# A change to a kernel

A Trainium2 kernel in raw Bass. Each change is traced through the code before it is run; then its result is given, and at the end why.

## The inputs

From the reference program:

~~~python
kernel_name = 'mk_macaron_d1_jaxref_r8_663ae5'
_drawn_inputs = setup_inputs
def setup_inputs(seed: int=0):
    np.random.seed(seed)
    _w = jnp.asarray
    def _L0_attn_setup():
        import jax, jax.numpy as jnp
        import numpy as np
        import math
        DIM_EMB = 128
        DIM_QK = 128
        DIM_V = 128
        NORM_FACT = 1.0 / math.sqrt(DIM_EMB)
        key = jax.random.key(seed)
        k0, k1, k2, k3 = jax.random.split(key, 4)
        x = jax.random.normal(k0, (4, 512, DIM_EMB), dtype=jnp.float32)
        s = 1.0 / math.sqrt(DIM_EMB)
        Wq = jax.random.uniform(k1, (DIM_QK, DIM_EMB), jnp.float32, -s, s)
        Wk = jax.random.uniform(k2, (DIM_QK, DIM_EMB), jnp.float32, -s, s)
        Wv = jax.random.uniform(k3, (DIM_V, DIM_EMB), jnp.float32, -s, s)
        return {'x': x, 'Wq': Wq, 'Wk': Wk, 'Wv': Wv}
    _L0_attn_in = _L0_attn_setup()
    def _L0_ffn_setup():
        import jax, jax.numpy as jnp
        import numpy as np
        TOP_K = 8
        key = jax.random.key(seed)
        ks = jax.random.split(key, 6)
        B, S, D, F, E = (2, 128, 128, 64, 64)
        x = jax.random.normal(ks[0], (B, S, D), dtype=jnp.float32)
        centroids = jax.random.normal(ks[1], (E, D), dtype=jnp.float32) * 0.05
        expert_biases = jnp.zeros((E,), dtype=jnp.float32)
        Ws_up = jax.random.normal(ks[2], (D, F), dtype=jnp.float32) / np.sqrt(D)
        Ws_down = jax.random.normal(ks[3], (F, D), dtype=jnp.float32) / np.sqrt(F)
        W_up = jax.random.normal(ks[4], (E, D, F), dtype=jnp.float32) / np.sqrt(D)
        W_down = jax.random.normal(ks[5], (E, F, D), dtype=jnp.float32) / np.sqrt(F)
        return {'x': x, 'centroids': centroids, 'expert_biases': expert_biases, 'Ws_up': Ws_up, 'Ws_down': Ws_down, 'W_up': W_up, 'W_down': W_down}
    _L0_ffn_in = _L0_ffn_setup()
    _d = {'L0_attn_x': _L0_attn_in['x'], 'L0_attn_Wq': _L0_attn_in['Wq'], 'L0_attn_Wk': _L0_attn_in['Wk'], 'L0_attn_Wv': _L0_attn_in['Wv'], 'L0_ffn_centroids': _L0_ffn_in['centroids'], 'L0_ffn_expert_biases': _L0_ffn_in['expert_biases'], 'L0_ffn_Ws_up': _L0_ffn_in['Ws_up'], 'L0_ffn_Ws_down': _L0_ffn_in['Ws_down'], 'L0_ffn_W_up': _L0_ffn_in['W_up'], 'L0_ffn_W_down': _L0_ffn_in['W_down']}
    _x0 = _d['L0_attn_x']
    _d['L0_attn_x'] = jax.random.normal(jax.random.fold_in(jax.random.key(seed), 1), (1, 2048, 128), dtype=_x0.dtype)
    del _x0
    return _d
def setup_inputs(seed=0):
    import zlib
    import numpy as np
    out = dict(_drawn_inputs(seed))
    spreads = {'L0_ffn_expert_biases': (0.0, 0.1)}
    factors = {}
    for name, (base, spread) in spreads.items():
        noise = np.random.default_rng([zlib.crc32(name.encode()), seed]).standard_normal(out[name].shape)
        drawn = base * np.exp(spread * noise) if base else spread * noise
        out[name] = jnp.asarray(drawn.astype(out[name].dtype))
    for name, factor in factors.items():
        out[name] = (out[name] * factor).astype(out[name].dtype)
    return out
~~~

## The kernel

This version passes the check below. Parts that the changes do not touch are left out, as marked.

~~~python
import itertools
from contextlib import ExitStack
import concourse.bass as bass
from concourse import mybir
F32 = mybir.dt.float32
F32R = mybir.dt.float32r
ALU = mybir.AluOpType
ACT = mybir.ActivationFunctionType
AX = mybir.AxisListType.X
P = 128
CH = 512
TPC = CH // P
EPS = 1e-5
TOP = 8
LAG = 4
NG, NGP = 3, 5
NH = 4
NB = 6
EARLY = 6
STORE = 30
GT = 2
PRE = 3
FIRST = 12
LEADS = (4, 2)
WARM = 5
T_XT, T_AFF = 12, 13
SHARE = (0, 0, 1, 7)
LOWEST = -3.4e38
TINY = 1e-15
def macaron_kernel(nc, x_d, wup_d, wdn_d, wsup_d, wsdn_d, cent_d, bias_d, wq_d, wk_d, wv_d, gates_d, out_d):
    T, D = x_d.shape
    E = cent_d.shape[1]
    F = wsup_d.shape[1]
    assert D == P and 2 * F == P and 2 * E == P and T % CH == 0
    NT = T // P
    NCH = T // CH
    PAIRS = E // 2
    UNITS = PAIRS + 1
    NQ = NT // GT
    GW = GT * P
    KB = T // CH
    NORM = 1.0 / float(D) ** 0.5
    NR = 14
    WP = 8
    PW = E * F // WP
    x_v = x_d.rearrange("(c p t) d -> p c t d", p=P, t=TPC)
    out_v = out_d.rearrange("(c p t) d -> p c t d", p=P, t=TPC)
    with ExitStack() as ctx:
        def sb(name, shape, dt=F32, stack=ctx):
            return stack.enter_context(nc.sbuf_tensor(name, shape, dt))
        def sem(name):
            return ctx.enter_context(nc.semaphore(name))
# ... lines 53 to 70 left out
        SM = E + F + 2 * D
# ... lines 72 to 80 left out
        LOADED = E + F + D
# ... lines 82 to 85 left out
        rec = sb("rec", [P, TPC, E])
# ... lines 87 to 97 left out
        biased_a, aff_a = sb("biased_a", [P, TPC, E], F32, ffn), sb("aff_a", [P, TPC, E], F32, ffn)
# ... lines 99 to 104 left out
        xnT, xn = [xnT_a, xnT_b], [xn_a, xn_b]
        biased, aff = [biased_a, biased_b], [aff_a, aff_b]
        pT = [sb("pT_hi", [P, 2, NT, GW], F32R), sb("pT_lo", [P, 2, NT, GW], F32R)]
        prow = sb("prow", [P, T])
# ... lines 109 to 113 left out
        bank = [ctx.enter_context(nc.psum_tensor(f"bank{i}", [P, CH], F32)) for i in range(4)]
        lrow = ctx.enter_context(nc.psum_tensor("lrow", [P, 4 * CH], F32))
        hid = [lrow[:, i * CH:(i + 1) * CH] for i in range(NH)]
        gate = [bank[3][:, :], bank[1][:, :]]
        yacc = [bank[0], bank[1]]
        mp, mq = bank[2], bank[3]
        tb, ob = [bank[2], bank[3]], [bank[0], bank[1]]
        s_x = [sem(f"x_in{c}") for c in range(NCH)]
        s_x0b = sem("x_in0_second_half")
        s_small, s_value, s_qk, s_bias = sem("small_in"), sem("value_in"), sem("qk_in"), sem("bias_in")
        s_eps, s_zero = sem("eps_made"), sem("cw_zeroed")
        j_out, j_aff, j_silu, j_hi, j_lo = (sem("shared_" + n) for n in ("and_aff", "aff_copied", "silu", "hi", "lo"))
        s_pad = sem("wsdn_pad_zeroed")
        f_xT, f_hi, f_lo, f_bias = (sem("first_" + n) for n in ("xT", "hi", "lo", "biased"))
        s_raw = [sem(f"raw_in{i}") for i in range(NR)]
        s_out = sem("out_stored")
        s_pool = sem("pool_step")
        s_id, s_spread = sem("ident_made"), sem("spread_made")
        s_wh, s_wl = sem("small_hi_made"), sem("small_lo_made")
        s_whi = sem("weight_piece_hi")
        s_w = sem("weight_piece_split")
        s_sel = sem("sel_piece_made")
        s_gates, s_gout = sem("gates_copied"), sem("gates_stored")
        s_wide = [sem(f"gates_spread{i}") for i in range(NB)]
        s_hid, s_gate = sem("hidden_ready"), sem("gate_ready")
# ... lines 139 to 141 left out
        s_dve = sem("dve_step")
        p_st, p_rs, p_xn, p_xT, p_hi, p_lo = (sem("p_" + n) for n in ("stats", "rstd", "xn", "xT", "hi", "lo"))
        p_aff, p_affs, p_bias, p_max, p_sil, p_top, p_w, p_inv, p_cw, p_cwT, p_cwr = (
            sem("p_" + n) for n in ("aff", "aff_read", "biased", "max", "sil", "top", "w", "inv", "cw", "cwT", "cwT_read"))
        z_y, z_yT, z_x = (sem("z_" + n) for n in ("y", "yT", "x"))
        e_y, e_yT, e_x, e_st, e_rs, e_xn, e_xT, e_hi, e_lo = (
# ... lines 148 to 155 left out
        def chunk(parts, c):
            return [a[:, c * CH:(c + 1) * CH] for a in parts]
        def proj_bank(c):
            return bank[0][:, :] if c == NCH - 1 else mq[:, :]
        def values(c, h):
            return v[h][:, c * TPC:(c + 1) * TPC, :]
        def early_unit(u, n):
            return n % NCH == 0 and 1 <= u <= EARLY
        def nth_gated(u, n):
            return n * PAIRS + u
        def nth_spread(u, n):
            return n // NCH * EARLY + u - 1
        def landed(u, n):
            slot, last = (nth_gated(u, n) - 1) % NB, nth_gated(u, n) - 1
            return sum(not early_unit(w % PAIRS + 1, w // PAIRS) for w in range(slot, last + 1, NB))
        def slot_of(u, n):
            return (nth_gated(u, n) - 1) % NB
        def place(u, n):
            return n * PAIRS + u + n // NCH
        def unit_at(U):
            f, at = divmod(U, NCH * PAIRS + 1)
            return ((at - 1) % PAIRS + 1, f * NCH + (at - 1) // PAIRS) if at else (0, f * NCH)
        def before(u, n):
            return unit_at(place(u, n) - 1)
        def joint(n):
            return n - n // NCH
        def on_pool(U):
            u, n = unit_at(U)
            return u % 3 != 0 and (u < UNITS - 1 or n % NCH < NCH - 1) and (n > 0 or u > EARLY)
        def lows(U, pool):
            return sum(on_pool(w) == pool for w in range(U + 1))
        def wait_low(eng, U):
            pool = on_pool(U)
            eng.wait_ge(s_glop if pool else s_glo, lows(U, pool))
        def flat(t):
            return t[:, :, :].rearrange("p t d -> p (t d)")
        def gated_at(U):
            if on_pool(U):
                return gated[:, (lows(U, True) - 1) % NG, :]
            return hid[U % NH]
        def low_part(eng, U):
            m = P if unit_at(U)[0] else F
            eng.wait_ge(s_ghi, U + 1)
            return eng.tensor_tensor(gpart[1][0:m, U % NGP, :], gated_at(U)[0:m, :],
                                     gpart[0][0:m, U % NGP, :].bitcast(F32), ALU.subtract)
        def wait_hid_free(eng, U):
            if on_pool(U):
                eng.wait_ge(s_gated, nth_gated(*unit_at(U)))
            else:
                wait_low(eng, U)
        def piece(k, part):
            w = (wup[part], flat(wdn[part]))[k % 2]
            return w[:, (k // 2) * PW:(k // 2 + 1) * PW]
        block = ctx.enter_context(nc.Block())
        @block.sync
        def _(sp):
            def load_x(c):
                sp.dma_start(x[:, c * TPC:(c + 1) * TPC, :], x_v[:, c, :, :]).then_inc(s_x[c], 16)
# ... lines 214 to 217 left out
            def load_piece(k):
                if k >= NR:
                    sp.wait_ge(s_w, k - NR + 1)
                src = (wup_d, wdn_d)[k % 2][:, (k // 2) * PW:(k // 2 + 1) * PW]
                sp.dma_start(raw[:, k % NR, :], src).then_inc(s_raw[k % NR], 16)
# ... lines 223 to 226 left out
            def store_gates(n):
                sp.wait_ge(s_gates, n + 1)
                sp.dma_start(gates_d[n], gates[:, :]).then_inc(s_gout, 16)
            for n in range(2 * NCH):
# ... lines 231 to 256 left out
        def _(pool):
            steps = [0]
            def link(ins):
                steps[0] += 1
                ins.then_inc(s_pool, 1)
                pool.wait_ge(s_pool, steps[0])
            def rstd(k, n, stats, done):
                pool.wait_ge(stats, n + 1)
                ve, y = (rs[:, k, i, :] for i in range(2))
                link(nc.gpsimd.tensor_scalar(ve, mv[:, k, :, 1], EPS, None, ALU.add))
                nc.gpsimd.tensor_tensor(y, ve, mhalf[:, :], ALU.pow).then_inc(done, 1)
            def piece_lo(k):
                pool.wait_ge(s_whi, k + 1)
                nc.gpsimd.tensor_tensor(piece(k, 1), raw[:, k % NR, :], piece(k, 0).bitcast(F32), ALU.subtract).then_inc(s_w, 1)
            def weights(n):
                pool.wait_ge(p_top, n + 1)
                nc.gpsimd.tensor_tensor(rec[:, :, :], rec[:, :, :], sil[:, :, :], ALU.mult).then_inc(p_w, 1)
            def normed_weights(n):
                pool.wait_ge(p_inv, n + 1)
                inv = wsum[:, 1, :].unsqueeze(2).to_broadcast([P, TPC, E])
                nc.gpsimd.tensor_tensor(cw2[:, :, 0:E], rec[:, :, :], inv, ALU.mult).then_inc(p_cw, 1)
            def value_parts(c):
                pool.wait_ge(e_xn, TPC * (c + 1))
                nc.gpsimd.tensor_copy(values(c, 0), xn2[:, :, :]).then_inc(e_vhi, 1)
                pool.wait_ge(e_vhi, c + 1)
                nc.gpsimd.tensor_tensor(values(c, 1), xn2[:, :, :], values(c, 0).bitcast(F32), ALU.subtract).then_inc(e_v, 1)
            nc.gpsimd.memset(eps[:, 0:1], EPS).then_inc(s_eps, 1)
# ... lines 284 to 291 left out
            for f in range(2):
                for c in range(NCH):
# ... lines 294 to 299 left out
                    for u in range(min(c, 1), UNITS):
                        if on_pool(place(u, n)):
                            low_part(nc.gpsimd, place(u, n)).then_inc(s_glop, 1)
                        if n == 0 and u % 2 == 0 and PRE + u // 2 < 2 * WP:
                            piece_lo(PRE + u // 2)
                        if c + 1 < NCH:
                            if u == 3:
                                rstd(0, n + 1, p_st, p_rs)
                            if u == 18:
                                weights(n + 1)
                            if u == 21:
                                normed_weights(n + 1)
                        if f == 0 and c and u == 14:
                            rstd(1, c - 1, e_st, e_rs)
                        if f == 0 and c and u == 24:
                            value_parts(c - 1)
                if f == 0:
                    value_parts(NCH - 1)
        @block.scalar
        def _(act):
            def silu_unit(u, n):
                U = place(u, n)
                m = P if u else F
                act.wait_ge(s_hid, U + 1)
                dst = hid[U % NH]
                if early_unit(u, n):
                    if nth_gated(u, n) > NB:
                        act.wait_ge(s_gated, nth_gated(u, n) - NB)
                    dst = wide[:, slot_of(u, n), :]
                nc.scalar.activation(dst[0:m, :], hid[U % NH][0:m, :], ACT.Silu).then_inc(s_silu, 1)
            def hi_unit(u, n):
                U = place(u, n)
                m = P if u else F
                if u:
                    act.wait_ge(s_gated, nth_gated(u, n))
                else:
                    act.wait_ge(s_silu, U + 1)
                if U >= NGP:
                    act.wait_ge(s_down, U - NGP + 1)
                nc.scalar.copy(gpart[0][0:m, U % NGP, :], gated_at(U)[0:m, :]).then_inc(s_ghi, 1)
            def pro_hi(n):
                act.wait_ge(p_xT, n + 1)
                nc.scalar.copy(xnT[n // NCH][0][:, n % 2, :], mp[:, :]).then_inc(p_hi, 1)
            def joint_aff(n):
                act.wait_ge(j_out, joint(n))
                nc.scalar.copy(affT[:, :], mq[0:E, :]).then_inc(j_aff, 1)
            def joint_silu(n):
                nc.scalar.activation(mq[E:P, :], mq[E:P, :], ACT.Silu).then_inc(j_silu, 1)
            def joint_hi(n):
                act.wait_ge(j_silu, joint(n))
                nc.scalar.copy(shared[E:P, :], mq[E:P, :]).then_inc(j_hi, 1)
            def pro_sil(n):
                if n == NCH:
                    act.wait_ge(p_affs, n)
                else:
                    act.wait_ge(p_bias, n)
                dst = flat(sil) if n == NCH else mp[:, 0:TPC * E]
                nc.scalar.activation(dst, flat(aff[n // NCH]), ACT.Silu).then_inc(p_sil, 1)
            def pro_cwT(n):
                act.wait_ge(p_cwT, n + 1)
                if n % NCH == 0:
                    nc.scalar.copy(cwT[:, :], mp[:, :]).then_inc(p_cwr, 1)
                if n:
                    act.wait_ge(s_gout, 16 * n)
                nc.scalar.copy(gates[:, :], mp[0:E, :]).then_inc(s_gates, 1)
            def epi_y(n):
                act.wait_ge(s_down, place(PAIRS, n) + 1)
                if n:
                    act.wait_ge(e_yT, n)
                nc.scalar.mul(yT[:, :], yacc[n % 2][:, :], 0.5).then_inc(e_y, 1)
            def last_rms():
                nc.scalar.activation(eps[:, 4:5], eps[:, 0:1], ACT.Sqrt)
                act.wait_ge(e_st, NCH)
                nc.scalar.activation(rs[:, 1, 0, :], mv[:, 1, :, 1], ACT.Sqrt, bias=eps[:, 0:1]).then_inc(e_rs, 1)
                nc.scalar.activation(eps[:, 5:6], eps[:, 0:1], ACT.Exp)
            def epi_hi(c):
                act.wait_ge(e_xT, c + 1)
                nc.scalar.copy(chunk(kT, c)[0], mq[:, :]).then_inc(e_hi, 1)
            def epi_proj_hi(c):
                act.wait_ge(e_pr, c + 1)
                nc.scalar.copy(chunk(qT, c)[0], proj_bank(c)).then_inc(e_prhi, 1)
            def turned_hi():
                act.wait_ge(w_T, 1)
                nc.scalar.copy(qT[0][:, 0:2 * D], bank[1][:, 0:2 * D]).then_inc(w_hi, 1)
            def qk_hi():
                act.wait_ge(w_A, 1)
                nc.scalar.copy(wqk[0], bank[1][:, 2 * D:3 * D]).then_inc(w_Ahi, 1)
            def piece_hi(k):
                act.wait_ge(s_raw[k % NR], 16 * (k // NR + 1))
                nc.scalar.copy(piece(k, 0), raw[:, k % NR, :]).then_inc(s_whi, 1)
            def make_sel():
                cols = spread[:, 0:2 * EARLY].bitcast(F32).rearrange("p (i e) -> p i e", e=2)
                nc.scalar.copy(sel[:, :, :, :], cols.unsqueeze(3).to_broadcast([P, EARLY, 2, F])).then_inc(s_sel, 1)
            def first_hi(h):
                act.wait_ge((f_xT, p_xT)[h], 1)
                nc.scalar.copy(xnT[0][0][:, 0, h * GW:(h + 1) * GW], (mp, mq)[h][:, 0:GW]).then_inc((f_hi, p_hi)[h], 1)
            act.dma_start(x[:, 2:TPC, :], x_v[:, 0, GT:TPC, :]).then_inc(s_x0b, 16)
            act.dma_start(rawd[0:F, :], wsdn_d).then_inc(s_value, 16)
# ... lines 398 to 406 left out
            for f in range(2):
                for c in range(NCH):
# ... lines 409 to 430 left out
                    for u in range(min(c, 1), UNITS):
# ... lines 432 to 444 left out
                            if u == 14:
                                joint_hi(n + 1)
                            if u == 16:
                                pro_sil(n + 1)
                            if u == 25:
                                pro_cwT(n + 1)
                        if c:
                            if u == 5:
                                epi_y(n - 1)
                            if f == 0 and u == 23:
                                epi_hi(c - 1)
                            if f == 0 and u == 27:
                                epi_proj_hi(c - 1)
                        if n == 0 and u == 13:
                            turned_hi()
                        if n == 0 and u == 19:
                            qk_hi()
                    if c == NCH - 1:
                        hi_unit(UNITS - 1, n)
                        if f == 0:
                            epi_y(n)
                            last_rms()
                            epi_hi(c)
                if f == 1:
                    act.wait_ge(s_down, place(PAIRS, 2 * NCH - 1) + 1)
                    act.wait_ge(e_yT, 2 * NCH - 1)
                    for h in range(2):
                        half = slice(h * GW, (h + 1) * GW)
                        nc.scalar.mul(yT[:, half], yacc[1][:, half], 0.5).then_inc(z_y, 1)
                    act.wait_ge(z_x, 2)
                    act.dma_start(out_v[:, NCH - 1, GT:TPC, :], x[:, NT - GT:NT, :]).then_inc(s_out, 16)
                    act.wait_ge(s_out, 16 * (NCH + 1))
                if f == 0:
                    def exp_bank(t, j):
                        if j == 0:
                            act.wait_ge(a_mx, t + 1)
                        if t:
                            act.wait_ge(a_t, KB * (t - 1) + j + 1)
                        nc.scalar.activation(prow[:, j * CH:(j + 1) * CH], lrow[:, j * CH:(j + 1) * CH], ACT.Exp,
                                             bias=nmax[:, t % 2:t % 2 + 1], accum_out=psums[:, t, j:j + 1]).then_inc(a_exp, 1)
                    def turn_hi(t, q):
                        act.wait_ge(a_t, 4 * t + q + 1)
                        if t // GT >= 2 and t % GT == 0 and q == 0:
                            act.wait_ge(a_o, t // GT - 1)
                        nc.scalar.copy(pT[0][:, t // GT % 2, 4 * q:4 * q + 4, t % GT * P:(t % GT + 1) * P],
                                       tb[q % 2][:, :].rearrange("p (k n) -> p k n", n=P)).then_inc(a_thi, 1)
                    def o_copy(g):
                        act.wait_ge(a_o, g + 1)
                        if g:
                            act.wait_ge(a_oT, g)
                        nc.scalar.copy(oT[0][:, :], ob[g % 2][:, 0:GW]).then_inc(a_oc, 1)
# ... lines 496 to 518 left out
        def _(dve):
            steps = [0]
            def link(ins):
                steps[0] += 1
                ins.then_inc(s_dve, 1)
                dve.wait_ge(s_dve, steps[0])
            def gate_unit(u, n):
                U = place(u, n)
# ... lines 527 to 539 left out
            def lo_unit(u, n):
                if not on_pool(place(u, n)):
                    low_part(nc.vector, place(u, n)).then_inc(s_glo, 1)
            def raw_stats(k, c, tiles):
                for i in tiles:
                    ins = nc.vector.bn_stats(stat[:, k, i, :], x[:, c * TPC + i, :])
                return ins
            def stats(k, c, done, tiles=range(TPC)):
                link(raw_stats(k, c, tiles))
                for i in range(TPC):
                    ins = nc.vector.bn_aggr(mv[:, k, i, :], stat[:, k, i, :])
                ins.then_inc(done, 1)
            def newton(k, ve, t, r):
                y = rs[:, k, 1, :]
                link(nc.vector.tensor_tensor(t, y, ve, ALU.mult))
                link(nc.vector.scalar_tensor_tensor(out=t, in0=t, scalar=-0.5, in1=y, op0=ALU.mult, op1=ALU.mult))
                link(nc.vector.scalar_tensor_tensor(out=r, in0=t, scalar=1.5, in1=y, op0=ALU.add, op1=ALU.mult))
            def normed(k, n, c, dst, ready, done, tiles):
                ve, t, r = (mp[:, TPC * E + (3 * k + i) * TPC:TPC * E + (3 * k + i + 1) * TPC] for i in range(3))
                if 0 in tiles:
                    dve.wait_ge(ready, n + 1)
                    dve.wait_ge(s_gates, n if k == 0 else n + 2)
                    link(nc.vector.tensor_scalar(ve, mv[:, k, :, 1], EPS, None, ALU.add))
                    newton(k, ve, t, r)
                for i in tiles:
                    nc.vector.scalar_tensor_tensor(out=dst[:, i, :], in0=x[:, c * TPC + i, :], scalar=mv[:, k, i, 0:1],
                                                   in1=r[:, i:i + 1].to_broadcast([P, D]), op0=ALU.subtract,
                                                   op1=ALU.mult).then_inc(done, 1)
            def attention_normed():
                dve.wait_ge(p_rs, NCH + 1)
                newton(0, *(rs[:, 0, i, :] for i in (0, 2, 3)))
                for i in range(TPC):
                    nc.vector.tensor_scalar(xn[1][:, i, :], x[:, i, :], mv[:, 0, i, 0:1],
                                            rs[:, 0, 3, i:i + 1], ALU.subtract, ALU.mult).then_inc(p_xn, 1)
            def last_normed():
                dve.wait_ge(e_rs, NCH)
                link(nc.vector.reciprocal(rs[:, 1, 3, :], rs[:, 1, 0, :]))
                for i in range(TPC):
                    nc.vector.tensor_scalar(xn2[:, i, :], x[:, NT - TPC + i, :], mv[:, 1, i, 0:1],
                                            rs[:, 1, 3, i:i + 1], ALU.subtract, ALU.mult).then_inc(e_xn, 1)
            def pro_lo(n):
                dve.wait_ge(p_hi, n + 1)
                hi, lo = (a[:, n % 2, :] for a in xnT[n // NCH])
                nc.vector.tensor_tensor(lo, mp[:, :], hi.bitcast(F32), ALU.subtract).then_inc(p_lo, 1)
            def joint_lo(n):
                dve.wait_ge(j_hi, joint(n))
                nc.vector.tensor_tensor(shared[0:F, :], mq[F:P, :], shared[F:P, :].bitcast(F32), ALU.subtract).then_inc(j_lo, 1)
            def bc(ap):
                return ap.unsqueeze(1).to_broadcast([P, TPC, E])
            def pro_aff(n, step):
                f = n // NCH
                ps = mp[:, 0:TPC * E].rearrange("p (t e) -> p t e", e=E)
                if step == 0:
                    dve.wait_ge(p_aff, n + 1)
                    link(nc.vector.tensor_scalar(rec[:, :, :], ps, 0.0, 2 * TINY, ALU.is_ge, ALU.mult))
                    nc.vector.scalar_tensor_tensor(out=aff[f][:, :, :], in0=ps, scalar=TINY, in1=rec[:, :, :],
                                                   op0=ALU.subtract, op1=ALU.add).then_inc(p_affs, 1)
                else:
                    nc.vector.tensor_tensor(biased[f][:, :, :], ps, bc(bias[:, :]), ALU.add).then_inc(p_bias, 1)
            def pro_top(n, step):
                b = biased[n // NCH]
                if step == 0:
                    dve.wait_ge(p_affs, n)
                    nc.vector.reciprocal(rec[:, :, :], aff[n // NCH][:, :, :])
                if step == 1:
                    dve.wait_ge(p_bias, n)
                    for i in range(TPC):
                        ins = nc.vector.max(top[:, i, :], b[:, i, :])
                    ins.then_inc(p_max, 1)
                if step == 2:
                    dve.wait_ge(p_max, n + 1)
                    for i in range(TPC):
                        ins = nc.vector.match_replace(rest[:, i, :], top[:, i, :], b[:, i, :], LOWEST)
                    link(ins)
                    if n == NCH:
                        out = other = rec[:, :, :]
                    else:
                        dve.wait_ge(p_sil, n + 1)
                        out, other = sil[:, :, :], mp[:, 0:TPC * E].rearrange("p (t e) -> p t e", e=E)
                    nc.vector.scalar_tensor_tensor(out=out, in0=rest[:, :, :], scalar=LOWEST, in1=other,
                                                   op0=ALU.is_equal, op1=ALU.mult).then_inc(p_top, 1)
            def first_normed():
                dve.wait_ge(p_rs, 1)
                link(nc.vector.reciprocal(rs[:, 0, 3, :], rs[:, 0, 0, :]))
                for i in range(TPC):
                    nc.vector.tensor_scalar(xn[0][:, i, :], x[:, i, :], mv[:, 0, i, 0:1],
                                            rs[:, 0, 3, i:i + 1], ALU.subtract, ALU.mult).then_inc(p_xn, 1)
            def first_lo(h):
                dve.wait_ge((f_hi, p_hi)[h], 1)
                hi, lo = (a[:, 0, h * GW:(h + 1) * GW] for a in xnT[0])
                nc.vector.tensor_tensor(lo, (mp, mq)[h][:, 0:GW], hi.bitcast(F32), ALU.subtract).then_inc((f_lo, p_lo)[h], 1)
            def first_top():
                b = biased[0]
# ... lines 633 to 644 left out
            def first_chosen():
                dve.wait_ge(p_sil, 1)
                dve.wait_ge(p_top, 1)
                nc.vector.scalar_tensor_tensor(out=rec[:, :, :], in0=rest[:, :, :], scalar=LOWEST, in1=sil[:, :, :],
                                               op0=ALU.is_equal, op1=ALU.mult).then_inc(p_w, 1)
            def chosen(n):
                dve.wait_ge(p_sil, n + 1)
                dve.wait_ge(p_top, n + 1)
                nc.vector.tensor_tensor(rec[:, :, :], rec[:, :, :], sil[:, :, :], ALU.mult).then_inc(p_w, 1)
            def first_weights(n):
                pro_sum(n)
                dve.wait_ge(p_inv, n + 1)
                inv = wsum[:, 1, :].unsqueeze(2).to_broadcast([P, TPC, E])
                few = 2 * EARLY
                nc.vector.tensor_tensor(rest[:, :, 0:few].bitcast(F32R), rec[:, :, 0:few], inv[:, :, 0:few], ALU.mult)
                link(nc.vector.tensor_tensor(cw2[:, :, 0:E], rec[:, :, :], inv, ALU.mult))
                nc.vector.tensor_tensor(cw2[:, :, E:E + few], cw2[:, :, 0:few], rest[:, :, 0:few], ALU.subtract).then_inc(p_cw, 1)
            def pro_sum(n):
                dve.wait_ge(p_w, n + 1)
                total = (mp if n else bank[0])[:, TPC * E:TPC * E + TPC] if n != NCH else wsum[:, 0, :]
                link(nc.vector.tensor_reduce(total, rec[:, :, :], AX, ALU.add))
                link(nc.vector.tensor_scalar(wsum[:, 0, :], total, 1e-8, None, ALU.add))
                nc.vector.reciprocal(wsum[:, 1, :], wsum[:, 0, :]).then_inc(p_inv, 1)
            def epi_x(n, c):
                dve.wait_ge(e_yT, n + 1)
                nc.vector.tensor_tensor(x[:, c * TPC:(c + 1) * TPC, :], x[:, c * TPC:(c + 1) * TPC, :],
                                        mq[:, :].rearrange("p (t d) -> p t d", d=D), ALU.add).then_inc(e_x, 1)
            def epi_lo(c):
                dve.wait_ge(e_hi, c + 1)
                hi, lo = chunk(kT, c)
                nc.vector.tensor_tensor(lo, mq[:, :], hi.bitcast(F32), ALU.subtract).then_inc(e_lo, 1)
            def epi_proj_lo(c):
                dve.wait_ge(e_prhi, c + 1)
                hi, lo = chunk(qT, c)
                nc.vector.tensor_tensor(lo, proj_bank(c), hi.bitcast(F32), ALU.subtract).then_inc(e_prlo, 1)
            def turned_lo():
                dve.wait_ge(w_hi, 1)
                nc.vector.tensor_tensor(qT[1][:, 0:2 * D], bank[1][:, 0:2 * D], qT[0][:, 0:2 * D].bitcast(F32), ALU.subtract).then_inc(w_lo, 1)
            def qk_lo():
                dve.wait_ge(w_Ahi, 1)
                nc.vector.tensor_tensor(wqk[1], bank[1][:, 2 * D:3 * D], wqk[0].bitcast(F32), ALU.subtract).then_inc(w_Alo, 1)
            def epi_stats(c):
                dve.wait_ge(e_x, c + 1)
                stats(1, c, e_st)
            def max_bank(t, j):
                dve.wait_ge(a_l, KB * t + j + 1)
                return nc.vector.reduce_max(pmax[:, j:j + 1], lrow[:, j * CH:(j + 1) * CH], AX)
            def row_max(t):
                if t >= 2:
                    dve.wait_ge(a_exp, KB * (t - 1))
                nc.vector.tensor_reduce(nmax[:, t % 2:t % 2 + 1], pmax[:, :], AX, ALU.max, negate=True).then_inc(a_mx, 1)
# ... lines 696 to 701 left out
            for f in range(2):
                for c in range(NCH):
# ... lines 704 to 707 left out
                            def pad_lo():
                                dve.wait_ge(s_pad, 1)
                                nc.vector.tensor_tensor(wsdn_pad[F:P, :], rawd[F:P, :], wsdn[0][F:P, :].bitcast(F32),
                                                        ALU.subtract).then_inc(s_wl, 1)
                            def small_lo(k, parts, whole, lo, hi):
                                dve.wait_ge(s_wh, k + 1)
                                nc.vector.tensor_tensor(parts[1][:, lo:hi], whole[:, lo:hi], parts[0][:, lo:hi].bitcast(F32),
                                                        ALU.subtract).then_inc(s_wl, 1)
# ... lines 716 to 726 left out
                    for u in range(min(c, 1), UNITS):
                        gate_unit(u, n)
                        if c or u > 1 - f:
                            lo_unit(*before(u, n))
                        if c + 1 < NCH:
# ... lines 732 to 738 left out
                                normed(0, n + 1, c + 1, xn[f], p_rs, p_xn, (0, 1))
                            if u == 6:
                                normed(0, n + 1, c + 1, xn[f], p_rs, p_xn, (2, 3))
                            if u == 9:
                                pro_lo(n + 1)
                            if u == 13:
                                pro_aff(n + 1, 0)
                            if u == 14:
                                pro_aff(n + 1, 1)
                            if u == 15:
                                pro_top(n + 1, 0)
                                joint_lo(n + 1)
                            if u == 16:
                                pro_top(n + 1, 1)
                            if u == 17:
                                pro_top(n + 1, 2)
                            if u == 20:
                                pro_sum(n + 1)
                        if c:
                            if u == 9:
                                epi_x(n - 1, c - 1)
                            if f == 0:
                                if u == 10:
                                    epi_stats(c - 1)
                                if u == 17:
                                    if c > 1:
                                        dve.wait_ge(e_v, c - 1)
                                    normed(1, c - 1, c - 1, xn2, e_rs, e_xn, (0, 1))
                                if u == 18:
                                    normed(1, c - 1, c - 1, xn2, e_rs, e_xn, (2, 3))
                                if u == 23:
                                    epi_lo(c - 1)
                                if u == 27:
                                    epi_proj_lo(c - 1)
                        if n == 0 and u == 14:
                            turned_lo()
                        if n == 0 and u == 20:
                            qk_lo()
                    if c == NCH - 1:
                        lo_unit(UNITS - 1, n)
                        if f == 1:
                            for h in range(2):
                                dve.wait_ge(z_yT, h + 1)
                                half = x[:, NT - TPC + h * GT:NT - TPC + (h + 1) * GT, :]
                                nc.vector.tensor_tensor(half, half, (mq, mp)[h][:, 0:GW].rearrange("p (t d) -> p t d", d=D),
                                                        ALU.add).then_inc(z_x, 1)
                        if f == 0:
# ... lines 786 to 796 left out
                    def turn_lo(t, q):
                        if t == 0 and q == 0:
                            dve.wait_ge(e_v, NCH)
                        dve.wait_ge(a_thi, 4 * t + q + 1)
                        at = (slice(None), t // GT % 2, slice(4 * q, 4 * q + 4), slice(t % GT * P, (t % GT + 1) * P))
                        nc.vector.tensor_tensor(pT[1][at], tb[q % 2][:, :].rearrange("p (k n) -> p k n", n=P),
                                                pT[0][at].bitcast(F32), ALU.subtract).then_inc(a_tlo, 1)
                    def inverse(g):
                        link(nc.vector.tensor_reduce(pinv[:, g % 2, :, 0], psums[:, GT * g:GT * (g + 1), :], AX, ALU.add))
                        link(nc.vector.reciprocal(pinv[:, g % 2, :, 1], pinv[:, g % 2, :, 0]))
                        link(nc.vector.tensor_scalar(pinv[:, g % 2, :, 0], pinv[:, g % 2, :, 1], NORM, None, ALU.mult))
                    def lo_o(g):
                        dve.wait_ge(a_oc, g + 1)
                        if g:
                            dve.wait_ge(a_oT, g)
                        nc.vector.tensor_tensor(oT[1][:, :], ob[g % 2][:, 0:GW], oT[0][:, :].bitcast(F32), ALU.subtract).then_inc(a_ol, 1)
                    def add_o(g):
                        dve.wait_ge(a_oT, g + 1)
                        inverse(g)
                        for i in range(GT):
                            ins = nc.vector.scalar_tensor_tensor(
                                out=x[:, GT * g + i, :], in0=ob[g % 2][:, GW + i * P:GW + (i + 1) * P],
                                scalar=pinv[:, g % 2, i, 0:1], in1=x[:, GT * g + i, :], op0=ALU.mult, op1=ALU.add)
                        ins.then_inc(a_x, 1)
# ... lines 821 to 858 left out
        def _(pe):
            def product(out, a, b):
                nc.tensor.matmul(out, a[0], b[1], start=True, stop=False)
                nc.tensor.matmul(out, a[1], b[0], start=False, stop=False)
                return nc.tensor.matmul(out, a[0], b[0], start=False, stop=True)
            def up(u, n):
                U = place(u, n)
                if n == 0 and u and (u - 1) % (PAIRS // WP) == 0:
                    pe.wait_ge(s_w, 2 * ((u - 1) // (PAIRS // WP)) + 1)
                if U >= NH:
                    wait_hid_free(pe, U - NH)
                w = [a[:, (u - 1) * P:u * P] for a in wup] if u else wsup
                product(hid[U % NH][0:P if u else F, :], w, [a[:, n % 2, :] for a in xnT[n // NCH]]).then_inc(s_hid, 1)
            def spread_gate(u, n):
                if early_unit(u, n):
                    if u > 2:
                        pe.wait_ge(s_gated, nth_gated(u - 2, n))
                    if u == 1:
                        pe.wait_ge(s_sel, n // NCH + 1)
                        if n:
                            pe.wait_ge(a_tlo, 4 * NT)
                    if u == 2 and n:
                        pe.wait_ge(a_x, NQ)
                    one = sel[:, u - 1, :, :].rearrange("p e f -> p (e f)")
                    nc.tensor.matmul(gate[(u + 1) % 2], one, cwT[:, :], start=True, stop=True).then_inc(s_gate, 1)
            def down(u, n):
                U = place(u, n)
# ... lines 886 to 895 left out
                nc.tensor.matmul(y, w[1], g[0], start=False, stop=False)
                nc.tensor.matmul(y, w[0], g[0], start=False, stop=(u == UNITS - 1)).then_inc(s_down, 1)
            def joint_product(n):
                pe.wait_ge(p_lo, n + 1)
                if n % NCH > 1:
                    pe.wait_ge(e_x, n - 1)
                else:
                    pe.wait_ge(s_gated, (n - 1) * PAIRS + EARLY)
                product(mq[:, :], [s[:, 0:E + F] for s in small], [a[:, n % 2, :] for a in xnT[n // NCH]]).then_inc(j_out, 1)
            def joint_turn(n):
                pe.wait_ge(j_aff, joint(n))
                for i in range(TPC):
                    ins = nc.tensor.transpose(mp[:, i * E:(i + 1) * E], affT[:, i * P:(i + 1) * P], ident[0:E, 0:E])
                ins.then_inc(p_aff, 1)
            def joint_down(n):
                if n == 1:
                    pe.wait_ge(w_Alo, 1)
                    pe.wait_ge(s_wl, 4)
                if n % NCH >= 2:
                    pe.wait_ge(e_y, n - 1)
                pe.wait_ge(j_lo, joint(n))
                y = yacc[n % 2][:, :]
                nc.tensor.matmul(y, wsdn_pad[:, :], shared[:, :], start=True, stop=False)
                nc.tensor.matmul(y, wsdn[0][:, :], shared[:, :], start=False, stop=False)
            def turn(src, ps, done):
                for i in range(TPC):
                    ins = nc.tensor.transpose(ps[:, i * P:(i + 1) * P], src[:, i * P:(i + 1) * P], ident[:, :])
                ins.then_inc(done, 1)
            def turn_tiles(src, ps, ready, n, done):
                for i in range(TPC):
                    pe.wait_ge(ready, TPC * n + i + 1)
                    ins = nc.tensor.transpose(ps[:, i * P:(i + 1) * P], src[:, i, :], ident[:, :])
                ins.then_inc(done, 1)
            def pro_xT(n):
                if n:
                    pe.wait_ge(s_gates, n)
                if n % NCH:
                    pe.wait_ge(p_xn, TPC * (n + 1))
                turn_tiles(xn[n // NCH], mp, p_xn, n, p_xT)
            def pro_aff(n):
                pe.wait_ge(p_lo, n + 1)
                for i in range(TPC):
                    ins = product(mp[:, i * E:(i + 1) * E], [a[:, n % 2, i * P:(i + 1) * P] for a in xnT[n // NCH]], cen)
                ins.then_inc(p_aff, 1)
            def pro_cw(n):
                pe.wait_ge(p_cw, n + 1)
                if n % NCH == 0:
                    turn(flat(cw2), mp, p_cwT)
                else:
                    for i in range(TPC):
                        ins = nc.tensor.transpose(mp[0:E, i * P:(i + 1) * P], cw2[:, i, 0:E], ident[:, :])
                    ins.then_inc(p_cwT, 1)
            def epi_yT(n):
                pe.wait_ge(e_y, n + 1)
                pe.wait_ge(j_lo, joint(n + 1))
                if 0 < n < NCH:
                    pe.wait_ge(e_prlo, n)
                elif n == 0:
                    pe.wait_ge(s_gated, EARLY)
                else:
                    pe.wait_ge(e_x, n)
                turn(yT, mq, e_yT)
            def epi_xT(c):
                pe.wait_ge(j_lo, min(c + 2, NCH - 1))
                turn_tiles(xn2, mq, e_xn, c, e_xT)
            def epi_proj(c):
                pe.wait_ge(e_lo, c + 1)
                product(proj_bank(c), wqk, chunk(kT, c)).then_inc(e_pr, 1)
            def turn_weights():
                pe.wait_ge(s_qk, 16 * 2)
                pe.wait_ge(s_gated, EARLY)
                for i in range(2):
                    ins = nc.tensor.transpose(bank[1][:, i * D:(i + 1) * D], raw_qk[:, i * D:(i + 1) * D], ident[:, :])
                ins.then_inc(w_T, 1)
            def qk_weights():
                pe.wait_ge(w_lo, 1)
                product(bank[1][:, 2 * D:3 * D], wqT, wkT).then_inc(w_A, 1)
            def keep_warm(times):
                for _ in range(times):
                    nc.tensor.matmul(bank[0][:, 0:GW], ident[:, :], ident[:, :].unsqueeze(1).to_broadcast([P, GW // P, P]),
                                     start=True, stop=True)
            def logits(t, j):
                if t:
                    pe.wait_ge(a_exp, KB * (t - 1) + j + 1)
                product(lrow[:, j * CH:(j + 1) * CH], [a[:, t * P:(t + 1) * P] for a in qT],
                        [a[:, j * CH:(j + 1) * CH] for a in kT]).then_inc(a_l, 1)
            def first_xT():
                for i in range(TPC):
                    h, at = i // GT, i % GT * P
                    pe.wait_ge(p_xn, i + 1)
                    ins = nc.tensor.transpose((mp, mq)[h][:, at:at + P], xn[0][:, i, :], ident[:, :])
                    if i % GT == GT - 1:
                        ins.then_inc((f_xT, p_xT)[h], 1)
            def first_aff():
                pe.wait_ge(s_wl, 1)
                for i in range(TPC):
                    pe.wait_ge((f_lo, p_lo)[i // GT], 1)
                    ins = product(bank[0][:, i * E:(i + 1) * E], [a[:, 0, i * P:(i + 1) * P] for a in xnT[0]], cen)
                ins.then_inc(p_aff, 1)
            def stay_awake(times):
                for _ in range(times):
                    nc.tensor.matmul(bank[1][:, 0:GW], ident[:, :], ident[:, :].unsqueeze(1).to_broadcast([P, GW // P, P]),
                                     start=True, stop=True)
            pe.wait_ge(s_id, 1)
            stay_awake(WARM)
            for f in range(2):
                for c in range(NCH):
# ... lines 1003 to 1014 left out
                    for u in range(min(c, 1), UNITS):
# ... lines 1016 to 1022 left out
                        if n or u != 3:
                            spread_gate(u, n)
                        if u > LAG or u == LAG and c == 0:
                            down(u - LAG, n)
                        elif c:
# ... lines 1028 to 1034 left out
                                joint_product(n + 1)
                            if u == 13:
                                joint_turn(n + 1)
                            if u == 24:
                                pro_cw(n + 1)
                        if c:
                            if u == 8:
                                epi_yT(n - 1)
                            if f == 0:
                                if u == 22:
                                    epi_xT(c - 1)
                                if u == 26:
                                    epi_proj(c - 1)
                        if n == 0 and u == 12:
                            turn_weights()
                        if n == 0 and u == 18:
                            qk_weights()
                    if c == NCH - 1:
                        for u in range(UNITS - LAG, UNITS):
                            down(u, n)
                        if f == 0:
# ... lines 1056 to 1058 left out
                        if f == 1:
                            pe.wait_ge(e_x, 2 * NCH - 1)
                            for h in range(2):
                                pe.wait_ge(z_y, h + 1)
                                for i in range(GT):
                                    at = (h * GT + i) * P
                                    ins = nc.tensor.transpose((mq, mp)[h][:, i * P:(i + 1) * P], yT[:, at:at + P], ident[:, :])
                                ins.then_inc(z_yT, 1)
                        if f == 0:
# ... lines 1068 to 1077 left out
                    def turn_p(t, q):
                        pe.wait_ge(a_exp, KB * t + q + 1)
                        if 4 * t + q >= 2:
                            pe.wait_ge(a_tlo, 4 * t + q - 1)
                        if q == 0 and t == T_XT:
                            pe.wait_ge(p_lo, NCH + 1)
                        if q == 0 and t == T_AFF:
                            pe.wait_ge(p_bias, NCH)
                        turn(prow[:, q * CH:(q + 1) * CH], tb[q % 2], a_t)
# ... lines 1087 to 1102 left out
                    def turn_o(g):
                        pe.wait_ge(a_ol, g + 1)
                        for i in range(GT):
                            ins = product(ob[g % 2][:, GW + i * D:GW + (i + 1) * D],
                                          [a[:, i * P:(i + 1) * P] for a in oT], wv)
                        ins.then_inc(a_oT, 1)
# ... lines 1109 to 1140 left out
def kernel(L0_attn_x, L0_attn_Wq, L0_attn_Wk, L0_attn_Wv, L0_ffn_centroids, L0_ffn_expert_biases,
# ... lines 1142 to 1163 left out
    args = [nc.dram_tensor("in_" + n, a.shape, mybir.dt.from_np(a.dtype), kind="ExternalInput").ap() for n, a in arrays.items()]
    gates = nc.dram_tensor("gates_dram", (2 * (b * s // CH), e, CH), F32, kind="Internal").ap()
    out = nc.dram_tensor("out_dram", (b * s, d), F32, kind="ExternalOutput").ap()
# ... lines 1167 to 1170 left out
~~~

## The check

Each version is built for the chip and then run in the instruction-level simulator with its race detector on. The run must end, and the outputs must be finite and agree with the reference within bounds. A version can fail by a data race, a semaphore race, a deadlock, NaN or inf, wrong values, a read of memory that it has not written, or a refusal by the build. The simulator fills memory that was never written with NaN and refuses most reads of bytes that still belong to an earlier tile. The race detector takes semaphore waits and drains, with what follows from them, as order. Queue order serves between TensorE's matmuls and transposes, except in the row-tile case below; on another engine it does not order a compute instruction's write after an earlier compute instruction's read, whatever the distance. It also counts as data races, when nothing orders them, two engines on one PSUM bank and 32-partition quadrant, reads included; two matmuls from different row tiles of one tiling mode into one bank and quadrant; and two Pool instructions in which different Q7 cores both read or both write the same 16 partitions, the cores being counted from each operand's start partition. A wait on an engine's compute instruction covers its earlier compute instructions. Most reads of SBUF or PSUM bytes last written under another tensor's name are refused, padding included.

## Change 1, to the kernel above

~~~diff
--- before.py
+++ after.py
@@ -123,6 +123,7 @@
         s_small, s_value, s_qk, s_bias = sem("small_in"), sem("value_in"), sem("qk_in"), sem("bias_in")
         s_eps, s_zero = sem("eps_made"), sem("cw_zeroed")
         j_out, j_aff, j_silu, j_hi, j_lo = (sem("shared_" + n) for n in ("and_aff", "aff_copied", "silu", "hi", "lo"))
+        p_rec = sem("p_reciprocal")
         s_pad = sem("wsdn_pad_zeroed")
         f_xT, f_hi, f_lo, f_bias = (sem("first_" + n) for n in ("xT", "hi", "lo", "biased"))
         s_raw = [sem(f"raw_in{i}") for i in range(NR)]
@@ -181,7 +182,9 @@
             return n - n // NCH
         def on_pool(U):
             u, n = unit_at(U)
-            return u % 3 != 0 and (u < UNITS - 1 or n % NCH < NCH - 1) and (n > 0 or u > EARLY)
+            if n == 0 and u < 25:
+                return u > EARLY and u % 2 == 1
+            return u == 15 or u % 3 != 0 and (u < UNITS - 1 or n % NCH < NCH - 1)
         def lows(U, pool):
             return sum(on_pool(w) == pool for w in range(U + 1))
         def wait_low(eng, U):
@@ -269,6 +272,7 @@
                 pool.wait_ge(s_whi, k + 1)
                 nc.gpsimd.tensor_tensor(piece(k, 1), raw[:, k % NR, :], piece(k, 0).bitcast(F32), ALU.subtract).then_inc(s_w, 1)
             def weights(n):
+                pool.wait_ge(p_rec, 2 * joint(n))
                 pool.wait_ge(p_top, n + 1)
                 nc.gpsimd.tensor_tensor(rec[:, :, :], rec[:, :, :], sil[:, :, :], ALU.mult).then_inc(p_w, 1)
             def normed_weights(n):
@@ -309,9 +313,9 @@
                                 weights(n + 1)
                             if u == 21:
                                 normed_weights(n + 1)
-                        if f == 0 and c and u == 14:
+                        if f == 0 and c and u == 12:
                             rstd(1, c - 1, e_st, e_rs)
-                        if f == 0 and c and u == 24:
+                        if f == 0 and c and u == 27:
                             value_parts(c - 1)
                 if f == 0:
                     value_parts(NCH - 1)
@@ -451,9 +455,9 @@
                         if c:
                             if u == 5:
                                 epi_y(n - 1)
-                            if f == 0 and u == 23:
+                            if f == 0 and u == 27:
                                 epi_hi(c - 1)
-                            if f == 0 and u == 27:
+                            if f == 0 and u == 31:
                                 epi_proj_hi(c - 1)
                         if n == 0 and u == 13:
                             turned_hi()
@@ -555,10 +559,11 @@
                 link(nc.vector.scalar_tensor_tensor(out=t, in0=t, scalar=-0.5, in1=y, op0=ALU.mult, op1=ALU.mult))
                 link(nc.vector.scalar_tensor_tensor(out=r, in0=t, scalar=1.5, in1=y, op0=ALU.add, op1=ALU.mult))
             def normed(k, n, c, dst, ready, done, tiles):
-                ve, t, r = (mp[:, TPC * E + (3 * k + i) * TPC:TPC * E + (3 * k + i + 1) * TPC] for i in range(3))
+                free = yacc[n % 2] if k else mp
+                ve, t, r = (free[:, TPC * E + i * TPC:TPC * E + (i + 1) * TPC] for i in range(3))
                 if 0 in tiles:
                     dve.wait_ge(ready, n + 1)
-                    dve.wait_ge(s_gates, n if k == 0 else n + 2)
+                    dve.wait_ge(e_y if k else s_gates, n + k)
                     link(nc.vector.tensor_scalar(ve, mv[:, k, :, 1], EPS, None, ALU.add))
                     newton(k, ve, t, r)
                 for i in tiles:
@@ -596,6 +601,10 @@
                                                    op0=ALU.subtract, op1=ALU.add).then_inc(p_affs, 1)
                 else:
                     nc.vector.tensor_tensor(biased[f][:, :, :], ps, bc(bias[:, :]), ALU.add).then_inc(p_bias, 1)
+            def reciprocal(n, half):
+                dve.wait_ge(p_affs, n)
+                some = slice(half * GT, (half + 1) * GT)
+                nc.vector.reciprocal(rec[:, some, :], aff[n // NCH][:, some, :]).then_inc(p_rec, 1)
             def pro_top(n, step):
                 b = biased[n // NCH]
                 if step == 0:
@@ -745,8 +754,10 @@
                                 pro_aff(n + 1, 0)
                             if u == 14:
                                 pro_aff(n + 1, 1)
+                                reciprocal(n + 1, 0)
                             if u == 15:
-                                pro_top(n + 1, 0)
+                                reciprocal(n + 1, 1)
+                            if u == 24:
                                 joint_lo(n + 1)
                             if u == 16:
                                 pro_top(n + 1, 1)
@@ -760,15 +771,15 @@
                             if f == 0:
                                 if u == 10:
                                     epi_stats(c - 1)
-                                if u == 17:
+                                if u == 20:
                                     if c > 1:
                                         dve.wait_ge(e_v, c - 1)
                                     normed(1, c - 1, c - 1, xn2, e_rs, e_xn, (0, 1))
-                                if u == 18:
+                                if u == 21:
                                     normed(1, c - 1, c - 1, xn2, e_rs, e_xn, (2, 3))
-                                if u == 23:
+                                if u == 27:
                                     epi_lo(c - 1)
-                                if u == 27:
+                                if u == 32:
                                     epi_proj_lo(c - 1)
                         if n == 0 and u == 14:
                             turned_lo()
@@ -1041,9 +1052,9 @@
                             if u == 8:
                                 epi_yT(n - 1)
                             if f == 0:
-                                if u == 22:
+                                if u == 26:
                                     epi_xT(c - 1)
-                                if u == 26:
+                                if u == 30:
                                     epi_proj(c - 1)
                         if n == 0 and u == 12:
                             turn_weights()
~~~

### Trace

1. Hunks in order.
 - New semaphore `p_rec`.
 - `on_pool`: new split of low parts between Pool and Vector; touches `s_glo`/`s_glop` counts, `gated` slots, `hid` reuse.
 - Pool `weights` gains a `p_rec` wait; `rstd(1,..)` 14→12; `value_parts` 24→27.
 - Scalar: `epi_hi` 23→27, `epi_proj_hi` 27→31.
 - `normed`: k=1 scratch goes from `mp` to `yacc[n % 2]`, wait from `s_gates` to `e_y`.
 - `reciprocal(n, half)` replaces the call `pro_top(n + 1, 0)`; `joint_lo` 15→24; `normed(1,..)` 17/18→20/21; `epi_lo` 23→27; `epi_proj_lo` 27→32.
 - PE: `epi_xT` 22→26, `epi_proj` 26→30.

2. Constants: T=2048, NCH=4, PAIRS=32, UNITS=33, so u reaches 32 and `epi_proj_lo` at 32 still runs in chunks 1, 2 and 3.

3. `p_rec`. Increments are two per call pair, for n+1 in {1,2,3,5,6,7}, all from Vector. The wait is `2 * joint(n)`: n=1 gives 2, n=3 gives 6, n=5 gives 8 (5-1=4), n=7 gives 12. Totals at those points are 2, 6, 8, 12. One engine raises it, in order, so no foreign increment can meet a wait. Vector needs nothing from `weights` before u=20, so u=14/15 are reached.

4. `rec`. `pro_aff(n,0)` writes it, then reads it after a `link`, raising `p_affs`. `reciprocal` waits `p_affs >= n` (n=0 raises none there), so both halves overwrite after that read. The older reader is Pool's `normed_weights(n-1)`. It raises `p_cw`, PE waits that in `pro_cw`, and later raises `p_aff`, which `pro_aff` waits. The two halves are disjoint and read `aff`, fully written. Pool reads all of `rec` after both increments. Legal: SBUF to SBUF on Vector.

5. Scratch in `yacc`. Chunk c=1 calls n=0: bank0, columns 256 to 267; c=2 calls n=1: bank1; c=3 calls n=2: bank0. Active accumulation in chunk c is `yacc[c % 2]`, the other bank. The last reader of the borrowed bank is Scalar's `epi_y(c-1)` at u=5, and `dve.wait_ge(e_y, n + 1)` gives e_y>=c. `epi_y` itself waited for `s_down` of the previous chunk's last unit, so no PE write is pending there. Every scratch value is written before it is read. For k=0 the offset `TPC*E + i*TPC` equals the old one with k=0.

6. Who writes the borrowed bank next? `joint_down(n+1)` writes `yacc[(c+1) % 2]`, the same bank. Its e_y wait would not order the Vector reads, but `pe.wait_ge(j_lo, joint(n))` does: `joint_lo(n+1)` now runs at u=24, after `normed` at 20 and 21, and a wait on it covers earlier Vector instructions. For c=1: `joint_lo(2)`, before `joint_down(2)` into bank0. For c=2: `joint_lo(3)`, before bank1. For c=3 bank0 is later `proj_bank(3)` behind `e_lo`, and PE has already waited for `e_xn` in `epi_xT(2)` at u=26, which also covers a `keep_warm` in the tail.

7. Does the late `joint_lo` deadlock PE? The call site of `joint_down` is left out. For n=1 it waits `w_Alo`, raised by Vector at u=20 of chunk 0, because bank1 holds the weight product until then; the printed `down(u - LAG, n)` from u=5 needs the group opened. So the printed lines place it around the chunk start, after u=24 of the previous chunk. `epi_yT` waits `joint(n+1)` at u=8 of the next chunk, already reached. `epi_xT(c-1)` at u=26 waits min(c+1,3): c=1 needs 2, raised at Vector u=24 of that chunk; c=3 needs 3, raised earlier. Vector at 24 needs only PE work through about unit 24. No cycle.

8. Bank3 (`mq`) in its longer hold. From u=15 to u=24 it carries the joint product. `epi_xT` at 26 waits `j_lo`. In chunk 0 no `epi_xT` exists and `epi_yT(0)` waits j_lo>=1. In f=1 the next writer is `epi_yT`, same wait. `shared[F:P]` is next overwritten at u=14 of the following chunk, after `joint_down` as before.

9. Moved epilogue chain: PE 26 → Scalar 27 → Vector 27 → PE 30 (`e_lo`) → Scalar 31 (`e_pr`) → Vector 32 (`e_prhi`). PE at 30 wants Vector iteration 27, which wants `up(27)`, issued. A PE wait for the hid of unit 27 belongs to `up(31)`, whose low part is in Vector iteration 28, after `epi_lo`. Then `epi_yT(1)` waits e_prlo>=1, given at c=1 u=32; the tail `epi_yT(3)` waits 3, given at c=3 u=32. `mq` is safe between.

10. Pool moves. `rstd(1)` at 12 waits `e_st`, raised at Vector 10; the earlier readers of `rs[:,1]` precede that on Vector. `value_parts` at 27 waits e_xn>=4c, raised at 21. Vector's next overwrite of `xn2`, u=20 of the next chunk, waits e_v>=c-1, which is then met. PE's earlier read of `xn2` is covered through `e_xT`, `e_hi` and `epi_lo`.

11. Removed `s_gates` wait: did anything lean on it? `mp` is written by `pro_sum` after `p_w`, itself behind `p_top` and `p_sil`. `pro_cw` waits `p_cw`, which follows `p_inv`. The chain on `mp` stands without it.

12. `on_pool`. Chunk 0: pool units 7,9,...,23, then 25,26,28,29,31,32. Other chunks add 15, so 13 to 17 run consecutively on Pool with NG=3. Counts come from `lows`, used alike by producer and waiter; u=0 is never on Pool. Unit 16 takes unit 13's slot. The slot wait lies in the left-out part of `gate_unit`; the rest of the slot logic is index-generic. Could a wait there cycle? Pool's low 13 needs `s_ghi` of 13, which needs gate 13 and PE's `down` of unit 8; Pool's preceding job waits Vector u=10. Weights at 18 wait Vector 17, which needs at most low 14. `pro_sum` at 20 waits Pool 18, needing high part 17 and, in chunk 0, `piece_hi(12)`. No cycle. `hid` reuse follows `wait_hid_free` with either branch.

13. Weight pieces in chunk 0: Pool still makes piece 3+u/2 at even u, ending at u=24. `up(21)` wants s_w>=11, given at Pool u=16 at the latest, while Pool carries fewer lows. Now-Vector lows such as 8 and 10 wait `s_ghi` of the preceding unit, which Scalar reaches.

14. Operand rules for the new PSUM scratch: each Vector instruction has one PSUM input (`ve`, `t` or `r`) with `rs` or `x` in SBUF, all F32. One extra semaphore; the total cannot be formed fully but the visible ones are under the 256 on the core, of which some are reserved.

15. Weighing: the riskiest new access is Vector's scratch in the idle y bank. It is opened by the `e_y` wait and closed by `pe.wait_ge(j_lo, joint(n))` together with `joint_lo` at u=24 for c=1 and c=2, and by PE's `e_xn` wait for c=3. The residual doubt is the hidden slot wait in `gate_unit` and the hidden call of `joint_down`. The forecast is a pass.

Verdict before the run: it passes the check (chance of passing: 84 in 100).

### Result

The version passed the check. It also gave the right result on a Trainium2 chip.

## Why change 1 passed

A near version failed with a data race:

~~~text
RaceCondition: Single-core race (core 0)
READ(aff_a) without proper synchronization with prior op WRITE(aff_a) which is DVE instruction #78, but this READ is only synchronized with DVE instructions through #77.
Prior Instruction I-3247 : DVE TensorScalarPtr wait:S[dve_step]>=11 out=[dt.float32@aff_a_set:[[256, 128], [1, 256]]] in=[dt.float32@bank2_set:[[512, 128], [1, 256]], 0.000000000000001, dt.float32@rec_set:[[256, 128], [1, 256]]] op0=AluOpType.subtract reverse0=False op1=AluOpType.add reverse1=False apply_transpose=False is_tensor_scalar_addr=False is_scalar_tensor_tensor=True is_tensor_tensor_scan=False negate_second_output=False  update:S[p_aff_read]++1
[cut]
~~~

From that version to this one:

~~~diff
--- before.py
+++ after.py
@@ -273,4 +273,5 @@
                 nc.gpsimd.tensor_tensor(piece(k, 1), raw[:, k % NR, :], piece(k, 0).bitcast(F32), ALU.subtract).then_inc(s_w, 1)
             def weights(n):
+                pool.wait_ge(p_rec, 2 * joint(n))
                 pool.wait_ge(p_top, n + 1)
                 nc.gpsimd.tensor_tensor(rec[:, :, :], rec[:, :, :], sil[:, :, :], ALU.mult).then_inc(p_w, 1)
@@ -559,8 +560,9 @@
                 link(nc.vector.scalar_tensor_tensor(out=r, in0=t, scalar=1.5, in1=y, op0=ALU.add, op1=ALU.mult))
             def normed(k, n, c, dst, ready, done, tiles):
-                ve, t, r = (mp[:, TPC * E + (3 * k + i) * TPC:TPC * E + (3 * k + i + 1) * TPC] for i in range(3))
+                free = yacc[n % 2] if k else mp
+                ve, t, r = (free[:, TPC * E + i * TPC:TPC * E + (i + 1) * TPC] for i in range(3))
                 if 0 in tiles:
                     dve.wait_ge(ready, n + 1)
-                    dve.wait_ge(s_gates, n if k == 0 else n + 2)
+                    dve.wait_ge(e_y if k else s_gates, n + k)
                     link(nc.vector.tensor_scalar(ve, mv[:, k, :, 1], EPS, None, ALU.add))
                     newton(k, ve, t, r)
@@ -601,4 +603,5 @@
                     nc.vector.tensor_tensor(biased[f][:, :, :], ps, bc(bias[:, :]), ALU.add).then_inc(p_bias, 1)
             def reciprocal(n, half):
+                dve.wait_ge(p_affs, n)
                 some = slice(half * GT, (half + 1) * GT)
                 nc.vector.reciprocal(rec[:, some, :], aff[n // NCH][:, some, :]).then_inc(p_rec, 1)
~~~

The change takes the reciprocal out of `pro_top(n + 1, 0)`, which held `dve.wait_ge(p_affs, n)`, and splits it into two new Vector calls. `pro_aff(n, 0)` ends by writing `aff[f]` and raising `p_affs`. The reciprocal reads those bytes and overwrites `rec`, which that same instruction reads. The line that keeps both orders is the new `dve.wait_ge(p_affs, n)` in `reciprocal`. The count fits: `p_affs` rises once for each n from 1, so n = 1 waits for 1 and n = 5 for 5.

The near version lacks that wait. Its message names I-3247, the DVE `TensorScalarPtr` that writes `aff_a` from `bank2` and `rec` and updates `p_aff_read`. The read is synchronized only through DVE #77, one instruction short of the write, #78. The reader is not named; it is likely the first `reciprocal(1, 0)`.

The rule comes from the check and the message: on DVE a read needs a wait or an explicit drain that covers the earlier write. The Trainium skill's Vector engine page agrees that the DRAIN does not make a same-engine read-after-write safe. It also measures one intervening DVE op as removing the staleness, and the `biased` add stands between here, so harm on a chip from the near version is unclear (not run).

The `yacc` scratch and `p_rec` are further risks, closed by `e_y`, `j_lo`, for c=3 `e_xn`, and the doubled count.

The trace in hindsight. The forecast was right. Step 4 decided it: it quotes the `p_affs` wait and covers both the overwrite of `rec` and the read of `aff`, though only briefly.

Step 4's "older reader is Pool's `normed_weights(n-1)`" does not fit n = 1 and n = 5: the printed Pool call passes only 1, 2, 3, 5, 6, 7.
Step 13's "at Pool u=16 at the latest" holds but is loose: piece 10, the eleventh, is made at u=14. Its "`s_ghi` of the preceding unit" is wrong: `low_part` waits `U + 1`, its own unit.
Step 14's "each Vector instruction has one PSUM input" is wrong for the first, which reads only `mv` in SBUF.

Steps 7 and 12 rested on the hidden `joint_down` call and `gate_unit`. The result settles both doubts for this version: no deadlock and no race.

To carry over. When a Vector step is moved or split out of a function, check that the wait which ordered it after its own engine's earlier write goes along, with a count that fits the new call.
